# First full version: hand-synchronised five-engine kernel for layernorm, per-head attention, spiking FFN gate and residual over 16 batches

A Trainium2 kernel in raw Bass, reviewed for correctness before it was run.

## The reference

~~~python
import numpy as np
import jax
import jax.numpy as jnp
def _softmax(x, axis=-1):
    return jax.nn.softmax(x, axis=axis)
def _gelu(x):
    return jax.nn.gelu(x, approximate=True)
def _silu(x):
    return jax.nn.silu(x)
def _sigmoid(x):
    return jax.nn.sigmoid(x)
def _layernorm(x, axis=-1, eps=1e-05):
    m = jnp.mean(x, axis=axis, keepdims=True)
    v = jnp.var(x, axis=axis, keepdims=True)
    return (x - m) / jnp.sqrt(v + eps)
def _scatter_add(tgt, idx, src, axis=0):
    return tgt.at[idx].add(src)
def _segment_sum(src, seg, n):
    return jax.ops.segment_sum(src, seg, n)
kernel_name = 'mk_recurrent_d1_jaxref_r4_062429'
def setup_inputs(seed: int=0):
    np.random.seed(seed)
    _w = jnp.asarray
    def _L0_attn_setup():
        import jax, jax.numpy as jnp
        import numpy as np
        DIM = 256
        NUM_HEADS = 16
        DIM_HEAD = DIM // NUM_HEADS
        NORM = DIM_HEAD ** (-0.5)
        key = jax.random.key(seed)
        k0, k1, k2, k3 = jax.random.split(key, 4)
        B, N = (2, 512)
        x = jax.random.normal(k0, (B, N, DIM), dtype=jnp.float32)
        Wq = jax.random.normal(k1, (NUM_HEADS, DIM_HEAD, DIM_HEAD), dtype=jnp.float32) * DIM_HEAD ** (-0.5)
        Wp = jax.random.normal(k2, (DIM, DIM), dtype=jnp.float32) * DIM ** (-0.5)
        bp = jax.random.normal(k3, (DIM,), dtype=jnp.float32) * 0.01
        return {'x': x, 'Wq': Wq, 'Wp': Wp, 'bp': bp}
    _L0_attn_in = _L0_attn_setup()
    def _L0_ffn_setup():
        import jax, jax.numpy as jnp
        import numpy as np
        import math
        BETA = 0.9
        THRESHOLD = 1.0
        NUM_STEPS = 5
        ALPHA = 2.0
        @jax.custom_vjp
        def spike_fn(u):
            return (u > 0).astype(u.dtype)
        def _spike_fwd(u):
            return (spike_fn(u), u)
        def _spike_bwd(u, g):
            s = jnp.pi / 2.0 * ALPHA * u
            return (g * (ALPHA / 2.0) / (1.0 + s * s),)
        spike_fn.defvjp(_spike_fwd, _spike_bwd)
        key = jax.random.key(seed)
        k1, k2, k3 = jax.random.split(key, 3)
        n_embd = 256
        x = jax.random.normal(k1, (4, 512, n_embd), dtype=jnp.float32)
        W_fc = jax.random.normal(k2, (4 * n_embd, n_embd), dtype=jnp.float32) / math.sqrt(n_embd)
        W_proj = jax.random.normal(k3, (n_embd, 4 * n_embd), dtype=jnp.float32) / math.sqrt(4 * n_embd)
        return {'x': x, 'W_fc': W_fc, 'W_proj': W_proj}
    _L0_ffn_in = _L0_ffn_setup()
    _d = {'L0_attn_x': _L0_attn_in['x'], 'L0_attn_Wq': _L0_attn_in['Wq'], 'L0_attn_Wp': _L0_attn_in['Wp'], 'L0_attn_bp': _L0_attn_in['bp'], 'L0_ffn_W_fc': _L0_ffn_in['W_fc'], 'L0_ffn_W_proj': _L0_ffn_in['W_proj']}
    _x0 = _d['L0_attn_x']
    _d['L0_attn_x'] = jax.random.normal(jax.random.fold_in(jax.random.key(seed), 1), (16, 1024, 256), dtype=_x0.dtype)
    del _x0
    return _d
def reference(L0_attn_x, L0_attn_Wq, L0_attn_Wp, L0_attn_bp, L0_ffn_W_fc, L0_ffn_W_proj):
    def _L0_attn_ref(x, Wq, Wp, bp):
        import jax, jax.numpy as jnp
        import numpy as np
        DIM = 256
        NUM_HEADS = 16
        DIM_HEAD = DIM // NUM_HEADS
        NORM = DIM_HEAD ** (-0.5)
        B, N, D = x.shape
        xh = x.reshape(B, N, NUM_HEADS, DIM_HEAD)
        q = jnp.einsum('bnhd,hed->bnhe', xh, Wq)
        scores = jnp.einsum('bnhe,bmhe->bhnm', q, q)
        scores = scores / NORM
        attn = jax.nn.softmax(scores, axis=-1)
        res = jnp.einsum('bhnm,bmhe->bnhe', attn, q)
        y = res.reshape(B, N, D)
        y = y @ Wp.T + bp
        return y
    def _L0_ffn_ref(x, W_fc, W_proj):
        import jax, jax.numpy as jnp
        import numpy as np
        import math
        BETA = 0.9
        THRESHOLD = 1.0
        NUM_STEPS = 5
        ALPHA = 2.0
        @jax.custom_vjp
        def spike_fn(u):
            return (u > 0).astype(u.dtype)
        def _spike_fwd(u):
            return (spike_fn(u), u)
        def _spike_bwd(u, g):
            s = jnp.pi / 2.0 * ALPHA * u
            return (g * (ALPHA / 2.0) / (1.0 + s * s),)
        spike_fn.defvjp(_spike_fwd, _spike_bwd)
        h = jnp.square(jax.nn.relu(jnp.einsum('bsd,fd->bsf', x, W_fc)))
        y = jnp.einsum('bsf,df->bsd', h, W_proj)
        def step(mem, _):
            reset = jax.lax.stop_gradient(spike_fn(mem - THRESHOLD))
            mem_new = BETA * mem + y - reset * THRESHOLD
            spk = spike_fn(mem_new - THRESHOLD)
            return (mem_new, spk)
        mem0 = jnp.zeros_like(y)
        _, spks = jax.lax.scan(step, mem0, None, length=NUM_STEPS)
        return jnp.sum(spks, axis=0) / NUM_STEPS
    x = L0_attn_x
    xn = _layernorm(x, axis=-1)
    s = _L0_attn_ref(xn, L0_attn_Wq, L0_attn_Wp, L0_attn_bp)
    g = _silu(_L0_ffn_ref(xn, L0_ffn_W_fc, L0_ffn_W_proj))
    x = x + s * g
    return x
_drawn_inputs = setup_inputs
def setup_inputs(seed=0):
    import zlib
    import numpy as np
    out = dict(_drawn_inputs(seed))
    spreads = {}
    factors = {'L0_attn_bp': 8.0}
    for name, (base, spread) in spreads.items():
        noise = np.random.default_rng([zlib.crc32(name.encode()), seed]).standard_normal(out[name].shape)
        drawn = base * np.exp(spread * noise) if base else spread * noise
        out[name] = jnp.asarray(drawn.astype(out[name].dtype))
    for name, factor in factors.items():
        out[name] = (out[name] * factor).astype(out[name].dtype)
    return out
~~~

## The kernel

A first version; none has passed the check yet.

The kernel runs all 16 batches on one core with explicit semaphores. The attention stream of 64 steps per batch (scores, exp, PV) sets the pace, and most other matmuls (FC, Y, PROJ, and the next batch's transposes, Q, C and V) are spread between its steps by a cost-weighted schedule. Queries and keys are split into fp16 high and low parts, stacked on 65 partitions with a per-query stabiliser row, so that one fp16 matmul gives nearly fp32 scores already shifted for exp. The spike count becomes five threshold comparisons, and the silu gate is built from tanh so that ScalarE keeps to one table set.

~~~python
from contextlib import ExitStack
import concourse.bass as bass
from concourse import mybir
FP32 = mybir.dt.float32
FP16 = mybir.dt.float16
BF16 = mybir.dt.bfloat16
INT32 = mybir.dt.int32
ALU = mybir.AluOpType
ACT = mybir.ActivationFunctionType
AX = mybir.AxisListType
B, N, D = 16, 1024, 256
H, DH = 16, 16
F = 4 * D
P = 128
TT = N // P
KD = D // P
KF = F // P
HALF = 512
NH = N // HALF
G = 4
NG = H // G
UNITS = NH * NG
STEPS = UNITS * TT
STRIP = P // G
LN_EPS = 1e-5
BETA, THRESHOLD, SPIKE_STEPS = 0.9, 1.0, 5
QS = 1024.0
SCORE_SCALE = 4.0 / (QS * QS)
CROW = 4096.0
SHIFT = 15.5
R2MAX = 130.0
def spike_thresholds():
    import numpy as np
    def count(y):
        mem, spikes = np.float32(0), 0
        for _ in range(SPIKE_STEPS):
            reset = np.float32(mem - np.float32(THRESHOLD) > 0)
            mem = np.float32(np.float32(np.float32(BETA) * mem) + y) - reset * np.float32(THRESHOLD)
            spikes += int(mem - np.float32(THRESHOLD) > 0)
        return spikes
    found = []
    for k in range(1, SPIKE_STEPS + 1):
        low, high = 0, int(np.float32(64.0).view(np.int32))
        while high - low > 1:
            mid = (low + high) // 2
            low, high = (low, mid) if count(np.int32(mid).view(np.float32)) >= k else (mid, high)
        found.append(float(np.int32(high).view(np.float32)))
    return found
FC, Y, PROJ, XT, Q, C, V = "fc", "y", "proj", "xt", "q", "c", "v"
COST = {FC: 1.75, Y: 6.9, PROJ: 1.8, XT: 0.35, Q: 0.9, C: 0.45, V: 1.0}
COUNT = {FC: KF * NH, Y: TT // 2, PROJ: TT // 2, XT: KD * NH, Q: KD * NH, C: NH, V: TT // 2}
OWN_A = [(FC, k) for k in range(8)] + [(Y, k) for k in range(2)] + [(FC, k) for k in range(8, 16)] \
    + [(PROJ, k) for k in range(2)]
PREP = [(XT, k) for k in range(4)] + [(Q, k) for k in range(4)] + [(C, k) for k in range(2)] \
    + [(V, k) for k in range(4)]
OWN_B = [(Y, k) for k in range(2, 4)]
TAIL = [(PROJ, k) for k in range(2, 4)]
LAST_STEP = STEPS - 3
def schedule(prep):
    order = OWN_A + (PREP if prep else []) + OWN_B
    parts = {FC: 2, Y: 16, PROJ: 4, XT: 1, Q: 1, C: 1, V: 1}
    pieces = [(kind, k, part, parts[kind], n) for n, (kind, k) in enumerate(order) for part in range(parts[kind])]
    total = sum(COST[kind] for kind, _ in order)
    at, out, done = 0.0, [[] for _ in range(STEPS)], {}
    for piece in pieces:
        kind = piece[0]
        step = int(at / total * LAST_STEP)
        if kind == PROJ:
            step = max(step, STEPS // 2 + 3)
        step = max(step, max(done.values(), default=0))
        step = min(step, LAST_STEP)
        out[step].append(piece)
        done[(kind, piece[1])] = step
        at += COST[kind] / parts[kind]
    return out, done
def build(nc, x, wq_t, wp_s, bp, wfc_t, wproj_t, consts, q_scratch, c_scratch, out):
    thresholds = spike_thresholds()
    x_v = x.rearrange("b (p t) d -> b p t d", p=P)
    out_v = out.rearrange("b (p t) d -> b p t d", p=P)
    ctx = ExitStack()
    with ctx:
        def sb(name, shape, dtype):
            return ctx.enter_context(nc.sbuf_tensor(name, shape, dtype))
        def sem(name):
            return ctx.enter_context(nc.semaphore(name))
        w_fc = sb("w_fc", [P, KD, F], FP32)
        w_proj = sb("w_proj", [P, KF, D], FP32)
        w_p = sb("w_p", [P, NG // 2, D], FP32)
        w_q = sb("w_q", [P, KD, P], FP32)
        b_p = sb("b_p", [P, D], FP32)
        const = sb("const", [P, P + 2 + KD * H], FP32)
        ident = const[:, 0:P]
        strip_half = [const[:, P + i:P + i + 1] for i in range(2)]
        head_sum = sb("head_sum", [P, KD, H], BF16)
        minus_half = sb("minus_half", [P, TT], FP32)
        x_tok = sb("x_tok", [P, TT, D], FP32)
        stats = sb("stats", [P, TT, 6], FP32)
        mean_var = sb("mean_var", [P, TT, 2], FP32)
        var_eps = sb("var_eps", [P, TT], FP32)
        rstd = sb("rstd", [P, TT], FP32)
        xn_t = sb("xn_t", [P, KD, N], FP32)
        q_hi = sb("q_hi", [P, KD, N], FP16)
        q_lo = sb("q_lo", [P, KD, N], FP16)
        q_sq = sb("q_sq", [P, KD, N], BF16)
        c_row = sb("c_row", [H, N], FP16)
        key_stack = sb("key_stack", [65, H, N], FP16)
        query_stack = sb("query_stack", [65, H, N], FP16)
        v_stage = sb("v_stage", [P, TT, D], FP32)
        v_ones = sb("v_ones", [P, TT, H, STRIP], FP32)
        NE = 4
        e = sb("e", [P, NE, 2, HALF], FP32)
        recip = sb("recip", [P, HALF], FP32)
        recip_b = sb("recip_b", [P, HALF], FP32)
        res = sb("res", [P, NH, NG // 2, HALF], FP32)
        r = sb("r", [P, 2, HALF], FP32)
        h_t = sb("h_t", [P, KF, HALF], FP32)
        y_sb = sb("y_sb", [P, 2, HALF], FP32)
        cnt = sb("cnt", [P, TT // 2, HALF], FP32)
        th = sb("th", [P, HALF], FP32)
        x_out = sb("x_out", [P, TT // NH, D], FP32)
        s_b = sb("s_b", [P, HALF], FP32)
        c_min = sb("c_min", [H, 2], FP32)
        scores = [ctx.enter_context(nc.psum_tensor(f"scores{i}", [P, 2, HALF], FP32)) for i in range(2)]
        acc = [ctx.enter_context(nc.psum_tensor(f"acc{i}", [P, HALF], FP32)) for i in range(2)]
        aux = [ctx.enter_context(nc.psum_tensor(f"aux{i}", [P, HALF], FP32)) for i in range(2)]
        w_in, wq_in, w_set, v_set = sem("w_in"), sem("wq_in"), sem("w_set"), sem("v_set")
        x_in, x_again, out_done = sem("x_in"), sem("x_again"), sem("out_done")
        q_out, c_out = sem("q_out"), sem("c_out")
        stack_in = [sem(f"stack_in{g}") for g in range(NG)]
        scored, pv_done = sem("scored"), sem("pv_done")
        pe_done = {kind: sem(f"pe_{kind}") for kind in COUNT}
        exp_done, xnt_set, v_staged, y_set, th_set = (sem(n) for n in ("exp_done", "xnt_set", "v_staged", "y_set", "th_set"))
        stat_set, aggr_set, xn_set = sem("stat_set"), sem("aggr_set"), sem("xn_set")
        relu_set, qhi_set, qlo_set, c_set = sem("relu_set"), sem("qhi_set"), sem("qlo_set"), sem("c_set")
        min_set = sem("min_set")
        cnt_link, gate_set = sem("cnt_link"), sem("gate_set")
        norm_link, res_set = sem("norm_link"), sem("res_set")
        s_set, comb_link, comb_set = sem("s_set"), sem("comb_link"), sem("comb_set")
        veps_set, rstd_set, h_set, sq_set, vones_set = (sem(n) for n in ("veps_set", "rstd_set", "h_set", "sq_set", "vones_set"))
        def wait(eng, semaphore, value):
            if not (isinstance(value, int) and value <= 0):
                eng.wait_ge(semaphore, value)
        def wait_apart(eng, constant_sem, constant, semaphore, value):
            if not isinstance(value, int):
                value = eng.snap(value)
            eng.wait_ge(constant_sem, constant)
            wait(eng, semaphore, value)
        def emptied(kind, b, k):
            return {FC: (relu_set, b * 16 + (k + 1)), Y: (y_set, b * 4 + (k + 1)), PROJ: (s_set, b * 4 + (k + 1)),
                    XT: (xnt_set, b * 4 + (k + 1)), Q: (qlo_set, b * 4 + (k + 1)), C: (c_set, b * 2 + (k + 1)),
                    V: (v_staged, b * 4 + (k + 1))}[kind]
        block = ctx.enter_context(nc.Block())
        def batches(eng, body):
            body(0, True)
            with eng.Fori(1, B - 1) as b:
                body(b, True)
            body(B - 1, False)
        @block.sync
        def _(sp):
            for dst, src in ((const[:, :], consts), (w_fc[:, :, :], wfc_t), (w_proj[:, :, :], wproj_t),
                             (w_p[:, :, :], wp_s), (b_p[:, :], bp.rearrange("(a d) -> a d", a=1).broadcast_to((P, D)))):
                sp.dma_start(dst, src).then_inc(w_in, 16)
            sp.wait_ge(w_set, 1)
            for h in range(H):
                p = DH * h % P
                sp.dma_start(w_q[p:p + DH, h // 8, p:p + DH], wq_t[h, :, :]).then_inc(wq_in, 16)
            def load_x(b):
                wait(sp, pe_done[XT], b * 4)
                sp.dma_start(x_tok[:, :, :], x_v[b, :, :, :]).then_inc(x_in, 16)
            def store_q(b):
                sp.wait_ge(qlo_set, b * 4 + 4)
                for g in range(NG):
                    wait(sp, stack_in[g], b * 112)
                for part, q in enumerate((q_hi, q_lo)):
                    for k in range(KD):
                        sp.dma_start(q_scratch[8 * k:8 * k + 8, part, :, :].rearrange("h e n -> h e n"),
                                     q[:, k, :]).then_inc(q_out, 16)
                sp.wait_ge(c_set, b * 2 + 2)
                sp.dma_start(c_scratch, c_row[:, :]).then_inc(c_out, 16)
                sp.wait_ge(q_out, b * 64 + 64)
                sp.wait_ge(c_out, b * 16 + 16)
            def load_stack(b, g):
                wait(sp, scored, (b - 1) * 128 + (NG + g + 1) * 16)
                heads = slice(G * g, G * g + G)
                for rep in range(2):
                    sp.dma_start(query_stack[32 * rep:32 * rep + 32, heads, :],
                                 q_scratch[heads, :, :, :].rearrange("h s e n -> (s e) h n")).then_inc(stack_in[g], 16)
                    for part in range(2):
                        row = 32 * part + 16 * rep
                        sp.dma_start(key_stack[row:row + 16, heads, :],
                                     q_scratch[heads, part, :, :].rearrange("h e n -> e h n")).then_inc(stack_in[g], 16)
                sp.dma_start(query_stack[64:65, heads, :],
                             c_scratch[heads, :].rearrange("(a h) n -> a h n", a=1)).then_inc(stack_in[g], 16)
            def store_out(b, half):
                sp.wait_ge(comb_set, b * 4 + (2 * half + 2))
                sp.dma_start(out_v[b, :, 4 * half:4 * half + 4, :], x_out[:, :, :]).then_inc(out_done, 16)
            def load_again(b, half):
                wait(sp, out_done, b * 32 + 16 * half)
                sp.dma_start(x_out[:, :, :], x_v[b, :, 4 * half:4 * half + 4, :]).then_inc(x_again, 16)
            load_x(0)
            store_q(0)
            for g in range(NG):
                load_stack(0, g)
            def body(b, prep):
                load_again(b, 0)
                if prep:
                    load_x(b + 1)
                store_out(b, 0)
                load_again(b, 1)
                if prep:
                    store_q(b + 1)
                    for g in range(NG):
                        load_stack(b + 1, g)
                store_out(b, 1)
            batches(sp, body)
            sp.wait_ge(out_done, B * 32)
        @block.tensor
        def _(pe):
            def aux_part(b, piece, before):
                kind, k, part, parts, n = piece
                bank = aux[n % 2]
                if part == 0:
                    wait(pe, *before)
                if kind == FC:
                    half, f = k // KF, k % KF
                    ins = nc.tensor.matmul(bank[:, :], w_fc[:, part, f * P:(f + 1) * P],
                                           xn_t[:, part, half * HALF:(half + 1) * HALF], start=part == 0, stop=part == 1)
                elif kind == Y:
                    t, f = part // KF, part % KF
                    if part == 0:
                        pe.wait_ge(h_set, b * 16 + (8 * (k // 2) + 1))
                    if part < KF:
                        pe.wait_ge(h_set, b * 16 + (8 * (k // 2) + f + 1))
                    col = (2 * k + t) % 4 * P
                    ins = nc.tensor.matmul(bank[:, t * D:(t + 1) * D], h_t[:, f, col:col + P], w_proj[:, f, :],
                                           start=f == 0, stop=f == KF - 1)
                elif kind == PROJ:
                    t, pair = part // 2, part % 2
                    half = k // 2
                    if part == 0:
                        pe.wait_ge(res_set, b * 8 + (4 * half + 4))
                    col = (2 * k + t) % 4 * P
                    ins = nc.tensor.matmul(bank[:, t * D:(t + 1) * D], res[:, half, pair, col:col + P], w_p[:, pair, :],
                                           start=pair == 0, stop=pair == 1)
                elif kind == XT:
                    chunk, half = k % 2, k // 2
                    pe.wait_ge(xn_set, b * 8 + (4 * half + 4))
                    for t in range(4):
                        ins = nc.tensor.transpose(bank[:, t * P:(t + 1) * P],
                                                  x_tok[:, 4 * half + t, chunk * P:(chunk + 1) * P], ident)
                elif kind == Q:
                    chunk, half = k % 2, k // 2
                    pe.wait_ge(xnt_set, b * 4 + 4)
                    ins = nc.tensor.matmul(bank[:, :], w_q[:, chunk, :], xn_t[:, chunk, half * HALF:(half + 1) * HALF],
                                           start=True, stop=True)
                elif kind == C:
                    pe.wait_ge(sq_set, b * 4 + (2 * k + 2))
                    for chunk in range(KD):
                        ins = nc.tensor.matmul(bank[0:H, :], head_sum[:, chunk, :], q_sq[:, chunk, k * HALF:(k + 1) * HALF],
                                               start=chunk == 0, stop=chunk == KD - 1)
                else:
                    for t in range(2):
                        for chunk in range(KD):
                            ins = nc.tensor.matmul(bank[:, t * D + chunk * P:t * D + (chunk + 1) * P],
                                                   xn_t[:, chunk, (2 * k + t) * P:(2 * k + t + 1) * P],
                                                   w_q[:, chunk, :], start=True, stop=True)
                if part == parts - 1:
                    ins.then_inc(pe_done[kind], 1)
            def pv(b, i):
                unit, j = i // TT, i % TT
                half, g = unit // NG, unit % NG
                if j == 0:
                    wait(pe, res_set, b * 8 + (unit - 1))
                    if half == 0:
                        pe.wait_ge(vones_set, b * 4 + (g + 1))
                pe.wait_ge(exp_done, b * 128 + (2 * i + 2))
                for n in range(G):
                    tile = (2 * i + n // 2) % NE
                    ins = nc.tensor.matmul(acc[unit % 2][STRIP * n:STRIP * (n + 1), :], v_ones[:, j, G * g + n, :],
                                           e[:, tile, n % 2, :], start=j == 0, stop=j == TT - 1)
                ins.then_inc(pv_done, 1)
            pe.wait_ge(w_in, 5 * 16)
            pe.wait_ge(wq_in, H * 16)
            pe.wait_ge(w_set, 4)
            for n, (kind, k) in enumerate(PREP):
                before = emptied(PREP[n - 2][0], 0, PREP[n - 2][1]) if n >= 2 else (w_in, 0)
                aux_part(0, (kind, k, 0, 1, n), before)
            pe.wait_ge(v_set, 2)
            def body(b, prep):
                steps, _ = schedule(prep)
                order = [(b, kind, k) for kind, k in OWN_A] + ([(b + 1, kind, k) for kind, k in PREP] if prep else []) \
                    + [(b, kind, k) for kind, k in OWN_B + TAIL]
                if isinstance(b, int) and b == 0:
                    ahead = [(0, V, 2), (0, V, 3)]
                else:
                    ahead = [(b - 1, PROJ, 2), (b - 1, PROJ, 3)]
                def before(n):
                    batch, kind, k = (ahead + order)[n]
                    return emptied(kind, batch, k)
                for i in range(STEPS):
                    unit, j = i // TT, i % TT
                    half, g = unit // NG, unit % NG
                    if j == 0 and half == 0:
                        pe.wait_ge(stack_in[g], b * 112 + 112)
                    for pair in range(2):
                        tile = 2 * i + pair
                        wait(pe, exp_done, b * 128 + (tile - 1))
                        for n in range(2):
                            head = G * g + 2 * pair + n
                            ins = nc.tensor.matmul(scores[tile % 2][:, n, :], key_stack[:, head, j * P:(j + 1) * P],
                                                   query_stack[:, head, half * HALF:(half + 1) * HALF],
                                                   start=True, stop=True)
                        ins.then_inc(scored, 1)
                    if i:
                        pv(b, i - 1)
                    for piece in steps[i]:
                        aux_part(order[piece[4]][0], piece, before(piece[4]))
                pv(b, STEPS - 1)
                for n, (kind, k) in enumerate(TAIL):
                    at = len(order) - 2 + n
                    for part in range(4):
                        aux_part(b, (kind, k, part, 4, at), before(at))
            batches(pe, body)
        @block.scalar
        def _(act):
            def evac(b, kind, k, bank):
                if kind == XT:
                    chunk, half = k % 2, k // 2
                    wait(act, pe_done[FC], b * 16)
                    wait(act, pe_done[V], b * 4)
                    act.wait_ge(pe_done[XT], b * 4 + (k + 1))
                    nc.scalar.activation(xn_t[:, chunk, half * HALF:(half + 1) * HALF], bank[:, :], ACT.Copy).then_inc(xnt_set, 1)
                elif kind == V:
                    wait(act, vones_set, b * 4)
                    act.wait_ge(pe_done[V], b * 4 + (k + 1))
                    nc.scalar.activation(v_stage[:, 2 * k:2 * k + 2, :], bank[:, :].rearrange("p (t d) -> p t d", t=2),
                                         ACT.Copy).then_inc(v_staged, 1)
                elif kind == Y:
                    wait(act, cnt_link, b * 20 + (k - 1) * 5)
                    act.wait_ge(pe_done[Y], b * 4 + (k + 1))
                    nc.scalar.activation(y_sb[:, k % 2, :], bank[:, :], ACT.Copy).then_inc(y_set, 1)
            def tanh(b, k):
                act.wait_ge(cnt_link, b * 20 + (k + 1) * 5)
                wait(act, gate_set, b * 4 + k)
                nc.scalar.activation(th[:, :], cnt[:, k, :], ACT.Tanh, scale=0.5 / SPIKE_STEPS).then_inc(th_set, 1)
            for n, (kind, k) in enumerate(PREP):
                if kind in (XT, V):
                    evac(0, kind, k, aux[n % 2])
            def body(b, prep):
                _, done = schedule(prep)
                order = OWN_A + (PREP if prep else []) + OWN_B
                tasks = []
                for n, (kind, k) in enumerate(order):
                    if kind in (XT, V, Y):
                        tasks.append((done[(kind, k)] + 1, n, kind, k))
                    if kind == Y:
                        tasks.append((min(done[(kind, k)] + 4, STEPS), n, "tanh", k))
                for i in range(STEPS + 1):
                    if i < STEPS:
                        for tile in (2 * i, 2 * i + 1):
                            act.wait_ge(scored, b * 128 + (tile + 1))
                            wait(act, pv_done, b * 64 + (tile // 2 - NE // 2 + 1))
                            nc.scalar.activation(e[:, tile % NE, :, :], scores[tile % 2][:, :, :], ACT.Exp,
                                                 scale=SCORE_SCALE).then_inc(exp_done, 1)
                    for at, n, kind, k in sorted(tasks, key=lambda task: (task[0], task[1])):
                        if at == i:
                            if kind == "tanh":
                                tanh(b, k)
                            else:
                                evac(b + 1 if kind in (XT, V) else b, kind, k, aux[n % 2])
            batches(act, body)
        @block.vector
        def _(dve):
            nc.vector.memset(w_q[:, :, :], 0.0).then_inc(w_set, 1)
            nc.vector.memset(minus_half[:, :], -0.5).then_inc(w_set, 1)
            nc.vector.memset(key_stack[64:65, :, :], CROW).then_inc(w_set, 1)
            dve.wait_ge(w_in, 5 * 16)
            nc.vector.tensor_copy(head_sum[:, :, :], const[:, P + 2:].rearrange("p (k h) -> p k h", k=KD)).then_inc(w_set, 1)
            nc.vector.memset(v_ones[:, :, :, :], 1.0).then_inc(v_set, 1)
            nc.vector.memset(c_min[:, :], 0.0).then_inc(v_set, 1)
            def ln_stats(b, t):
                if t == 0:
                    dve.wait_ge(x_in, b * 16 + 16)
                    wait(dve, xn_set, b * 8)
                nc.vector.bn_stats(stats[:, t, :], x_tok[:, t, :]).then_inc(stat_set, 1)
                if t == TT - 1:
                    wait_apart(dve, w_in, 5 * 16, stat_set, b * 8 + 8)
                    wait(dve, rstd_set, b)
                    for u in range(TT):
                        nc.vector.bn_aggr(mean_var[:, u, :], stats[:, u, :]).then_inc(aggr_set, 1)
            def ln_apply(b, t):
                dve.wait_ge(rstd_set, b + 1)
                nc.vector.tensor_scalar(x_tok[:, t, :], x_tok[:, t, :], mean_var[:, t, 0:1], rstd[:, t:t + 1],
                                        ALU.subtract, ALU.mult).then_inc(xn_set, 1)
            def q_split(b, k, bank):
                chunk, half = k % 2, k // 2
                cols = slice(half * HALF, (half + 1) * HALF)
                dve.wait_ge(pe_done[Q], b * 4 + (k + 1))
                wait(dve, q_out, b * 64)
                wait(dve, sq_set, b * 4)
                nc.vector.tensor_scalar(q_hi[:, chunk, cols], bank[:, :], QS, None, ALU.mult).then_inc(qhi_set, 1)
                dve.wait_ge(qhi_set, b * 4 + (k + 1))
                nc.vector.scalar_tensor_tensor(q_lo[:, chunk, cols], bank[:, :], QS, q_hi[:, chunk, cols],
                                               ALU.mult, ALU.subtract).then_inc(qlo_set, 1)
            def c_rows(b, k, bank):
                dve.wait_ge(pe_done[C], b * 2 + (k + 1))
                wait(dve, c_out, b * 16)
                wait(dve, min_set, b * 2)
                nc.vector.tensor_scalar(c_row[:, k * HALF:(k + 1) * HALF], bank[0:H, :], -1.0 / CROW,
                                        -SHIFT * QS * QS / CROW, ALU.mult, ALU.add).then_inc(c_set, 1)
                if k == NH - 1:
                    dve.wait_ge(c_set, b * 2 + 2)
                    nc.vector.tensor_reduce(c_min[:, 1:2], c_row[:, :], AX.X, ALU.min).then_inc(min_set, 1)
                    dve.wait_ge(min_set, b * 2 + 1)
                    nc.vector.tensor_tensor(c_min[:, 0:1], c_min[:, 0:1], c_min[:, 1:2], ALU.min).then_inc(min_set, 1)
            def relu(b, k, bank):
                dve.wait_ge(pe_done[FC], b * 16 + (k + 1))
                wait(dve, h_set, b * 16 + (k - 1))
                nc.vector.tensor_scalar(r[:, k % 2, :], bank[:, :], 0.0, None, ALU.max).then_inc(relu_set, 1)
            def spikes(b, k):
                dve.wait_ge(y_set, b * 4 + (k + 1))
                wait(dve, comb_link, (b - 1) * 4 + k + 1)
                link = b * 20 + k * 5
                nc.vector.tensor_scalar(cnt[:, k, :], y_sb[:, k % 2, :], thresholds[0], None, ALU.is_ge).then_inc(cnt_link, 1)
                for n in range(1, SPIKE_STEPS):
                    dve.wait_ge(cnt_link, link + n)
                    nc.vector.scalar_tensor_tensor(cnt[:, k, :], y_sb[:, k % 2, :], thresholds[n], cnt[:, k, :],
                                                   ALU.is_ge, ALU.add).then_inc(cnt_link, 1)
            def gate(b, k):
                dve.wait_ge(th_set, b * 4 + (k + 1))
                nc.vector.scalar_tensor_tensor(cnt[:, k, :], th[:, :], 1.0, cnt[:, k, :], ALU.add, ALU.mult).then_inc(gate_set, 1)
            def normalise(b, unit):
                half, g = unit // NG, unit % NG
                a = acc[unit % 2]
                links = b * 20 + unit // 2 * 5 + (unit % 2) * 2
                dve.wait_ge(pv_done, b * 64 + (unit + 1) * TT)
                if unit:
                    dve.wait_ge(res_set, b * 8 + unit)
                else:
                    wait(dve, res_set, b * 8)
                nc.vector.reciprocal(recip[:, :], a[:, :]).then_inc(norm_link, 1)
                wait_apart(dve, w_in, 5 * 16, norm_link, links + 1)
                nc.vector.stream_shuffle(recip_b[:, :], recip[:, :], [16 if g % 2 == 0 else 0] * 32).then_inc(norm_link, 1)
                dve.wait_ge(norm_link, links + 2)
                target = res[:, half, g // 2, :]
                if g % 2 == 0:
                    wait(dve, pe_done[PROJ], (b - 1) * 4 + (2 * half + 2))
                    nc.vector.scalar_tensor_tensor(target, a[:, :], strip_half[0], recip_b[:, :], ALU.mult, ALU.mult).then_inc(res_set, 1)
                else:
                    nc.vector.tensor_tensor(recip[:, :], a[:, :], recip_b[:, :], ALU.mult).then_inc(norm_link, 1)
                    dve.wait_ge(norm_link, links + 3)
                    nc.vector.scalar_tensor_tensor(target, recip[:, :], strip_half[1], target, ALU.mult, ALU.add).then_inc(res_set, 1)
            def combine(b, k, bank):
                dve.wait_ge(pe_done[PROJ], b * 4 + (k + 1))
                wait(dve, comb_link, b * 4 + k)
                for t in range(2):
                    ins = nc.vector.tensor_tensor(s_b[:, t * D:(t + 1) * D], bank[:, t * D:(t + 1) * D], b_p[:, :], ALU.add)
                ins.then_inc(s_set, 1)
                dve.wait_ge(s_set, b * 4 + (k + 1))
                dve.wait_ge(gate_set, b * 4 + (k + 1))
                nc.vector.scalar_tensor_tensor(s_b[:, :], s_b[:, :], 0.5 / SPIKE_STEPS, cnt[:, k, :],
                                               ALU.mult, ALU.mult).then_inc(comb_link, 1)
                dve.wait_ge(comb_link, b * 4 + (k + 1))
                dve.wait_ge(x_again, b * 32 + 16 * (k // 2 + 1))
                tiles = slice(2 * (k % 2), 2 * (k % 2) + 2)
                nc.vector.tensor_tensor(x_out[:, tiles, :], s_b[:, :].rearrange("p (t d) -> p t d", t=2),
                                        x_out[:, tiles, :], ALU.add).then_inc(comb_set, 1)
            for t in range(TT):
                ln_stats(0, t)
            for t in range(TT):
                ln_apply(0, t)
            for n, (kind, k) in enumerate(PREP):
                if kind == Q:
                    q_split(0, k, aux[n % 2])
                if kind == C:
                    c_rows(0, k, aux[n % 2])
            def body(b, prep):
                _, done = schedule(prep)
                order = OWN_A + (PREP if prep else []) + OWN_B
                tasks = []
                for n, (kind, k) in enumerate(order):
                    at, bank = done[(kind, k)], aux[n % 2]
                    if kind == FC:
                        tasks.append((at, n, relu, (b, k, bank)))
                    if kind == Y:
                        tasks.append((at + 1, n, spikes, (b, k)))
                        tasks.append((min(at + 4, STEPS), n, gate, (b, k)))
                    if kind == PROJ:
                        tasks.append((at, n, combine, (b, k, bank)))
                    if kind == Q:
                        tasks.append((at, n, q_split, (b + 1, k, bank)))
                    if kind == C:
                        tasks.append((at, n, c_rows, (b + 1, k, bank)))
                if prep:
                    for t in range(TT):
                        tasks.append((12 + t, -1, ln_stats, (b + 1, t)))
                        tasks.append((24 + t, -1, ln_apply, (b + 1, t)))
                for unit in range(UNITS):
                    tasks.append((TT * (unit + 1), 100, normalise, (b, unit)))
                for n, (kind, k) in enumerate(TAIL):
                    tasks.append((STEPS + 1, 100, combine, (b, k, aux[(len(order) + n) % 2])))
                for _, _, task, args in sorted(tasks, key=lambda task: (task[0], task[1])):
                    task(*args)
            batches(dve, body)
        @block.gpsimd
        def _(pool):
            def inv_std(b):
                wait(pool, xn_set, b * 8)
                wait_apart(pool, w_set, 2, aggr_set, b * 8 + 8)
                nc.gpsimd.tensor_scalar(var_eps[:, :], mean_var[:, :, 1], LN_EPS, None, ALU.add).then_inc(veps_set, 1)
                pool.wait_ge(veps_set, b + 1)
                nc.gpsimd.tensor_tensor(rstd[:, :], var_eps[:, :], minus_half[:, :], ALU.pow).then_inc(rstd_set, 1)
            def square_q(b, k):
                chunk, half = k % 2, k // 2
                cols = slice(half * HALF, (half + 1) * HALF)
                pool.wait_ge(qhi_set, b * 4 + (k + 1))
                wait(pool, pe_done[C], b * 2)
                nc.gpsimd.tensor_tensor(q_sq[:, chunk, cols], q_hi[:, chunk, cols], q_hi[:, chunk, cols], ALU.mult).then_inc(sq_set, 1)
            def place_v(b, g):
                wait(pool, pv_done, (b - 1) * 64 + (NG + g + 1) * TT)
                wait_apart(pool, v_set, 1, v_staged, b * 4 + 4)
                at = 16 * (g % 2)
                nc.gpsimd.tensor_copy(v_ones[:, :, G * g:G * g + G, at:at + DH],
                                      v_stage[:, :, G * g * DH:(G * g + G) * DH].rearrange("p t (h e) -> p t h e", h=G)).then_inc(vones_set, 1)
            def square_h(b, k):
                f = k % KF
                pool.wait_ge(relu_set, b * 16 + (k + 1))
                wait(pool, pe_done[Y], b * 4 + (2 * (k // KF)))
                nc.gpsimd.tensor_tensor(h_t[:, f, :], r[:, k % 2, :], r[:, k % 2, :], ALU.mult).then_inc(h_set, 1)
            pool.wait_ge(w_set, 2)
            inv_std(0)
            for k in range(4):
                square_q(0, k)
            pool.wait_ge(v_set, 1)
            for g in range(NG):
                place_v(0, g)
            def body(b, prep):
                _, done = schedule(prep)
                tasks = [(done[(FC, k)], square_h, (b, k)) for k in range(COUNT[FC])]
                if prep:
                    tasks.append((20, inv_std, (b + 1,)))
                    tasks += [(done[(Q, k)], square_q, (b + 1, k)) for k in range(COUNT[Q])]
                    tasks += [(max(done[(V, 3)] + 1, TT * (NG + g + 1)), place_v, (b + 1, g)) for g in range(NG)]
                for _, task, args in sorted(tasks, key=lambda task: task[0]):
                    task(*args)
            batches(pool, body)
def kernel(L0_attn_x, L0_attn_Wq, L0_attn_Wp, L0_attn_bp, L0_ffn_W_fc, L0_ffn_W_proj):
    import numpy as np
    import concourse.bacc as bacc
    from concourse.bass_utils import run_bass_kernel_spmd
    x, wq, wp, bp, wfc, wproj = (np.asarray(a) for a in (L0_attn_x, L0_attn_Wq, L0_attn_Wp, L0_attn_bp, L0_ffn_W_fc, L0_ffn_W_proj))
    wp_rows = wp.T.reshape(NG // 2, 2, G, DH, D)
    wp_s = wp_rows.transpose(2, 1, 3, 0, 4).reshape(P, NG // 2, D)
    ident = np.eye(P, dtype=np.float32)
    p = np.arange(P)
    strip = np.stack([(p % 32 < 16), (p % 32 >= 16)], 1).astype(np.float32)
    head_sum = np.zeros((P, KD, H), np.float32)
    for k in range(KD):
        head_sum[p, k, 8 * k + p // DH] = 1.0
    arrays = {
        "x": x, "wq_t": wq.transpose(0, 2, 1), "wp_s": wp_s, "bp": bp,
        "wfc_t": wfc.T.reshape(KD, P, F).transpose(1, 0, 2),
        "wproj_t": wproj.T.reshape(KF, P, D).transpose(1, 0, 2),
        "consts": np.concatenate([ident, strip, head_sum.reshape(P, -1)], 1),
    }
    arrays = {k: np.ascontiguousarray(v) for k, v in arrays.items()}
    nc = bacc.Bacc("TRN2", target_bir_lowering=False, num_devices=1)
    args = {k: nc.dram_tensor(k, v.shape, FP32, kind="ExternalInput").ap() for k, v in arrays.items()}
    q_scratch = nc.dram_tensor("q_scratch", (H, 2, DH, N), FP16, kind="Internal").ap()
    c_scratch = nc.dram_tensor("c_scratch", (H, N), FP16, kind="Internal").ap()
    out = nc.dram_tensor("out", (B, N, D), FP32, kind="ExternalOutput").ap()
    build(nc, **args, q_scratch=q_scratch, c_scratch=c_scratch, out=out)
    got = run_bass_kernel_spmd(nc, [arrays], core_ids=[0])
    return got.results[0]["out"]
~~~

## The check

The check is the build for the chip, then a run in the instruction-level simulator with its race detector on. The run must end, and the outputs must be finite and agree with the reference within bounds. The ways it can end:

A. it passes
B. a data race: two accesses to the same memory (SBUF, PSUM or DRAM) that nothing orders, a PSUM bank conflict among them
C. a semaphore race: a wait that different increments can meet, or an increment or clear that is not ordered with a wait and can change what the wait sees
D. deadlock or hang: instructions wait on each other for ever, whether the build finds the cycle, the simulator stops, or the run times out
E. NaN or inf turns up in an output or on the way
F. wrong values: finite, but they differ from the reference by more than the check allows
G. a read of memory that was never written or still holds another tile's data, or an access out of bounds
H. the build refuses the kernel: no space, an operand or instruction that the hardware rules do not allow, or a check of the builder such as low-precision accumulation
I. the chip stops the program with an error

## The review, before the run

**Space.** PSUM: scores 4 banks, acc 2, aux 2, exactly 8. SBUF tensors sum to about 212,016 bytes per partition against about 208 KiB, so they fit with under 1 KiB spare. There are 47 semaphores.

**Attention stream.**
- Scores tile `tile` waits `exp_done` for tile-2.
- Exp waits `pv_done` of step i-2, which matches `NE = 4`.
- PV waits both exps of its step. acc reuse waits `res_set` of unit-2.
- `place_v` waits for the second-half unit of the same heads. `load_stack` waits `scored` for that unit.
- The counts also hold across batches (128, 64, 8 and 112 per batch).

**Other buffers.**
- `r` is guarded by `h_set`, `h_t` by `pe_done[Y]`, and `y_sb` and `cnt` by `cnt_link` and `comb_link`.
- `q_hi`/`q_lo` are guarded by `q_out` and `sq_set`, `res` by `pe_done[PROJ]`, and `x_out` by `out_done` and `x_again`.
- DMA semaphores are waited only at full totals.
- `s_b` is rewritten by the next `combine` after a wait on `comb_link` only, not on the last read of `s_b`. Both are in order on VectorE, so this is a small risk.

**Layouts.** Key rows [hi, hi, lo, lo] against query rows [hi, lo, hi, lo] give the full product. The `w_p` row order (n, parity, dh) matches `res`. The shuffle masks 16 and 0 select the denominator rows. `store_q` writes a `[8,16,1024]` DRAM view from a `[128,1024]` tile, which relies on the DMA builder balancing unequal shapes.

**Numerics.** The exponent is 4(q·k − |q|² − 15.5). It is at least −62 on the diagonal and at most about 68 for |k|² = 130. c is about −37,000 at |q|² = 130, inside fp16. Rounding of c cancels in the softmax.

**PSUM flags.** Two groups share an aux bank only one after the other. The four PV groups sit in separate quadrants, which the Trainium skill's PSUM page treats as independent.

**Schedule against in-order engines (least trusted).** TensorE runs `steps[i]` after the scores of step i. ScalarE runs an XT evacuation at `done[(kind, k)] + 1`, after that iteration's two exps. An item that needs a ScalarE evacuation must therefore sit at step `done + 1` or later.

With prep, the total cost is 69.1 and `LAST_STEP` is 61, so the factor is 0.8828. The cost before XT0 is 14 + 13.8 + 14 + 3.6 = 45.4.

| item | at | step |
|---|---|---|
| XT0 | 45.40 | 40.08 → 40 |
| XT1 | 45.75 | 40.39 → 40 |
| XT2 | 46.10 | 40.70 → 40 |
| XT3 | 46.45 | 41.005 → 41 |
| Q0 | 46.80 | 41.31 → 41 |

XT2 has n = 22 and uses `aux[0]`, the bank of XT0. `before(22)` is `order[20]`, which is XT0 of batch b+1, so TensorE waits `xnt_set >= (b+1)*4+1` inside step 40.

The increment that would meet it is ScalarE's XT0 evacuation at iteration 41. It comes after exp tile 82, which waits `scored >= b*128 + 83`. Through step 40 TensorE has raised only 82, and tile 82 belongs to step 41. Each engine waits for the other, already in batch 0.

Moving XT2 alone would not suffice. Q0 at step 41 waits `xnt_set` for all four XTs, and XT3 is evacuated at iteration 42.

The prologue escapes because ScalarE evacuates there with no exps between. The other handovers hold:
- FC9 at 26 against Y1's evacuation at 25.
- V2 at 47 against 46, and V3 at 47 against 47.
- Y2 at 48 against 48.
- VectorE evacuations at `done` are not tied to later score steps.

Nothing before step 40 blocks. `normalise(3)` comes at 32 before PROJ0 at 36, and both `combine` calls come at 38 and 39 before XT0.

Chances: A 2%, B 5%, C 1%, D 79%, E 1%, F 2%, G 1%, H 8%, I 1%.

Forecast: D

## The result

The version failed with a data race.

~~~text
RaceCondition: Single-core race (core 0)
WRITE(s_b) without proper synchronization with prior op READ(s_b) which is DVE instruction #112, but this WRITE is only synchronized with DVE instructions through #111.
Prior Instruction I-5470 : DVE TensorTensor wait:S[x_again]>=16 out=[dt.float32@x_out_set:[[1024, 128], [1, 512]]] in=[dt.float32@s_b_set:[[512, 128], [1, 512]], dt.float32@x_out_set:[[1024, 128], [1, 512]]] op=AluOpType.add  update:S[comb_set]++1
Current Instruction I-5473 : DVE TensorTensor wait:S[comb_link]>=1 out=[dt.float32@s_b_set:[[512, 128], [1, 256]]] in=[dt.float32@aux1_set:[[512, 128], [1, 256]], dt.float32@b_p_set:[[256, 128], [1, 256]]] op=AluOpType.add 
~~~

## The repair

A later version passed the same check. Against the failing version:

~~~diff
--- before.py
+++ after.py
@@ -140,11 +140,9 @@
         def wait(eng, semaphore, value):
             if not (isinstance(value, int) and value <= 0):
                 eng.wait_ge(semaphore, value)
-        def wait_apart(eng, constant_sem, constant, semaphore, value):
-            if not isinstance(value, int):
-                value = eng.snap(value)
-            eng.wait_ge(constant_sem, constant)
+        def wait_apart(eng, semaphore, value):
             wait(eng, semaphore, value)
+            eng.nop(nofuse=True)
         def emptied(kind, b, k):
             return {FC: (relu_set, b * 16 + (k + 1)), Y: (y_set, b * 4 + (k + 1)), PROJ: (s_set, b * 4 + (k + 1)),
                     XT: (xnt_set, b * 4 + (k + 1)), Q: (qlo_set, b * 4 + (k + 1)), C: (c_set, b * 2 + (k + 1)),
@@ -168,9 +166,10 @@
                 wait(sp, pe_done[XT], b * 4)
                 sp.dma_start(x_tok[:, :, :], x_v[b, :, :, :]).then_inc(x_in, 16)
             def store_q(b):
-                sp.wait_ge(qlo_set, b * 4 + 4)
+                wait_apart(sp, qlo_set, b * 4 + 4)
                 for g in range(NG):
                     wait(sp, stack_in[g], b * 112)
+                    sp.nop(nofuse=True)
                 for part, q in enumerate((q_hi, q_lo)):
                     for k in range(KD):
                         sp.dma_start(q_scratch[8 * k:8 * k + 8, part, :, :].rearrange("h e n -> h e n"),
@@ -180,7 +179,7 @@
                 sp.wait_ge(q_out, b * 64 + 64)
                 sp.wait_ge(c_out, b * 16 + 16)
             def load_stack(b, g):
-                wait(sp, scored, (b - 1) * 128 + (NG + g + 1) * 16)
+                wait_apart(sp, scored, (b - 1) * 128 + (NG + g + 1) * 16)
                 heads = slice(G * g, G * g + G)
                 for rep in range(2):
                     sp.dma_start(query_stack[32 * rep:32 * rep + 32, heads, :],
@@ -352,7 +351,7 @@
                 tasks = []
                 for n, (kind, k) in enumerate(order):
                     if kind in (XT, V, Y):
-                        tasks.append((done[(kind, k)] + 1, n, kind, k))
+                        tasks.append((done[(kind, k)], n, kind, k))
                     if kind == Y:
                         tasks.append((min(done[(kind, k)] + 4, STEPS), n, "tanh", k))
                 for i in range(STEPS + 1):
@@ -384,8 +383,8 @@
                     wait(dve, xn_set, b * 8)
                 nc.vector.bn_stats(stats[:, t, :], x_tok[:, t, :]).then_inc(stat_set, 1)
                 if t == TT - 1:
-                    wait_apart(dve, w_in, 5 * 16, stat_set, b * 8 + 8)
-                    wait(dve, rstd_set, b)
+                    wait_apart(dve, rstd_set, b)
+                    wait_apart(dve, stat_set, b * 8 + 8)
                     for u in range(TT):
                         nc.vector.bn_aggr(mean_var[:, u, :], stats[:, u, :]).then_inc(aggr_set, 1)
             def ln_apply(b, t):
@@ -439,7 +438,7 @@
                 else:
                     wait(dve, res_set, b * 8)
                 nc.vector.reciprocal(recip[:, :], a[:, :]).then_inc(norm_link, 1)
-                wait_apart(dve, w_in, 5 * 16, norm_link, links + 1)
+                wait_apart(dve, norm_link, links + 1)
                 nc.vector.stream_shuffle(recip_b[:, :], recip[:, :], [16 if g % 2 == 0 else 0] * 32).then_inc(norm_link, 1)
                 dve.wait_ge(norm_link, links + 2)
                 target = res[:, half, g // 2, :]
@@ -452,7 +451,7 @@
                     nc.vector.scalar_tensor_tensor(target, recip[:, :], strip_half[1], target, ALU.mult, ALU.add).then_inc(res_set, 1)
             def combine(b, k, bank):
                 dve.wait_ge(pe_done[PROJ], b * 4 + (k + 1))
-                wait(dve, comb_link, b * 4 + k)
+                wait(dve, comb_set, b * 4 + k)
                 for t in range(2):
                     ins = nc.vector.tensor_tensor(s_b[:, t * D:(t + 1) * D], bank[:, t * D:(t + 1) * D], b_p[:, :], ALU.add)
                 ins.then_inc(s_set, 1)
@@ -483,7 +482,7 @@
                     if kind == FC:
                         tasks.append((at, n, relu, (b, k, bank)))
                     if kind == Y:
-                        tasks.append((at + 1, n, spikes, (b, k)))
+                        tasks.append((at, n, spikes, (b, k)))
                         tasks.append((min(at + 4, STEPS), n, gate, (b, k)))
                     if kind == PROJ:
                         tasks.append((at, n, combine, (b, k, bank)))
@@ -506,7 +505,7 @@
         def _(pool):
             def inv_std(b):
                 wait(pool, xn_set, b * 8)
-                wait_apart(pool, w_set, 2, aggr_set, b * 8 + 8)
+                wait_apart(pool, aggr_set, b * 8 + 8)
                 nc.gpsimd.tensor_scalar(var_eps[:, :], mean_var[:, :, 1], LN_EPS, None, ALU.add).then_inc(veps_set, 1)
                 pool.wait_ge(veps_set, b + 1)
                 nc.gpsimd.tensor_tensor(rstd[:, :], var_eps[:, :], minus_half[:, :], ALU.pow).then_inc(rstd_set, 1)
@@ -518,7 +517,7 @@
                 nc.gpsimd.tensor_tensor(q_sq[:, chunk, cols], q_hi[:, chunk, cols], q_hi[:, chunk, cols], ALU.mult).then_inc(sq_set, 1)
             def place_v(b, g):
                 wait(pool, pv_done, (b - 1) * 64 + (NG + g + 1) * TT)
-                wait_apart(pool, v_set, 1, v_staged, b * 4 + 4)
+                wait_apart(pool, v_staged, b * 4 + 4)
                 at = 16 * (g % 2)
                 nc.gpsimd.tensor_copy(v_ones[:, :, G * g:G * g + G, at:at + DH],
                                       v_stage[:, :, G * g * DH:(G * g + G) * DH].rearrange("p t (h e) -> p t h e", h=G)).then_inc(vones_set, 1)
~~~

## Which parts matter

Each of these was run through the same check:

- only the part of the repair at lines 455 to 486 (from `wait(dve, comb_link, b * 4 + k)`) of the failing version: deadlocked ("DeadlockException: Deadlock detected! / simulate(): machine quiescent with 5 timeline(s) still parked — deadlock: /   core 0 I-122: parked on SemWait { wait: SyncWait { sync_type: semaphore, id: 132, ant_name: Some("qlo_set"), wait_mode: sem_ge_imm, wait_value: Some(8), wait_reg: None }, receive_overhead_ns: 0 }")
- the repair without its part at lines 171 to 183 (from `sp.wait_ge(qlo_set, b * 4 + 4)`) of the failing version: passed the check
- the repair without its part at lines 455 to 486 (from `wait(dve, comb_link, b * 4 + k)`) of the failing version: failed with a data race, as before

## Why

The race is in `combine`, on the single scratch tile `s_b`. Each call touches `s_b` four times, all on VectorE:

1. Two `tensor_tensor` instructions write its halves, and the second raises `s_set`.
2. A `scalar_tensor_tensor` multiplies it in place and raises `comb_link`.
3. A `tensor_tensor` reads it, adds it into `x_out`, and raises `comb_set`.

The next call starts by writing `s_b` again, and its guard is `wait(dve, comb_link, b * 4 + k)`. `comb_link` is raised by access 2. The last reader is access 3, and it signals only `comb_set`. The guard therefore covers the multiply but not the read after it.

The message fits this one instruction apart. Its current instruction waits `S[comb_link]>=1`, which is `b = 0`, `k = 1`. It reads aux1, and PROJ 1 is entry n = 19 of `OWN_A`, so its bank is `aux[19 % 2]`. The prior instruction waits `S[x_again]>=16`, adds into `x_out` and updates `comb_set`, so it is the last step of the `k = 0` call. It is DVE #112, and the wait reaches only #111, the multiply. For `k = 0` of batch 0 the helper drops the wait because its value is 0, so `k = 1` is the first place where the fault can show.

The curing line is `wait(dve, comb_set, b * 4 + k)`. `comb_set` rises once per call, four per batch, and is raised by the reading instruction itself. The write now starts after that read has completed, and the same holds from batch to batch. This is real ordering, not a way of quieting the detector. The repair without the part at lines 455 to 486 failed with the race as before. That part also moves `spikes` from `at + 1` to `at`. Those calls do not touch `s_b`, so by reading the wait line is the active one; the two were not run apart.

That part alone does not pass: it deadlocked. The parked instruction printed is a wait on `qlo_set` for 8. The message names no engine, but by its low number and fixed value it is SP's wait in `store_q(1)`, in the body of batch 0. The line printed names no other waiter, but the code gives a cycle behind it:

- TensorE issues scores 80 and 81 in step 40, then XT0, XT1 and XT2 in the same step. XT2 reuses XT0's bank and waits `xnt_set >= 5`.
- ScalarE has XT0's evacuation at `done + 1`, iteration 41, after the exp that waits `scored >= 83`. TensorE has raised 82.

TensorE waits for the evacuation, ScalarE waits for scores that TensorE issues later, and Q of batch 1 never runs. The repair's change to `tasks.append((done[(kind, k)], n, kind, k))` puts the evacuation in iteration 40, after exps whose scores exist. It breaks this cycle by reading; it was not run alone.

The part at lines 171 to 183 (the `nop`s in `store_q` and `load_stack`) is not needed, since the repair passed without it. The new body of `wait_apart` and its other call sites do not bear on `s_b`. No run shown separates them, so whether they are needed is open. The smallest repair the evidence suggests trying is the `comb_set` wait plus the ScalarE task step; it was not run, so whether it passes is open.

## On a chip

By reading, the semaphore cycle described above would hang the printed kernel on a chip too, since it rests on the kernel's own waits. Whether the race alone would do harm there, the evidence does not settle. The Trainium skill's VectorE page measures stale same-engine reads after writes when no semaphore stands between, and says an instruction that is not held can start before the previous one ends, but it gives no measurement of a write overtaking an earlier read, which is the hazard here. The new write begins at the columns the earlier add reads first, so harm looks unlikely by the code, yet nothing shown guarantees it.

## The review in hindsight

The review found the exact place and let it go: "`s_b` is rewritten by the next `combine` after a wait on `comb_link` only, not on the last read of `s_b`. Both are in order on VectorE, so this is a small risk." It let program order on one engine make the risk small, without checking whether that counts as synchronisation. The code argues against that: `combine` puts `dve.wait_ge(s_set, ...)` and `dve.wait_ge(comb_link, ...)` between its own VectorE instructions, and `spikes` and `normalise` do the same at each link. The review already saw that the guard stops short of the last read; the step it got wrong was the weight it gave to engine order.

The order of the faults was also in its own numbers. It placed the two `combine` calls at 38 and 39 and its deadlock at step 40, so an unordered access in `combine` would be met first. B got 5%.

The deadlock was a real finding, though not the first failure. With the race part repaired alone, the run stopped in a deadlock on `qlo_set` at 8, which fits the XT2 cycle it worked out, and the later version moved the ScalarE evacuations to `done`.

## What to carry to other kernels

When a scratch buffer is reused, find its last reader on each engine that reads it and check that the guard covers that instruction's completion, not just an earlier step of the same chain. Off TensorE, do not accept "same engine, in order" as the ordering: this check's race detector reported a write after a read of the same bytes by two VectorE instructions because no semaphore wait covered the read. When two faults are found, place both on the timeline, a deadlock only where every engine is parked or done, because the earlier one decides how the run ends, and a repair of the first may only uncover the second.
